# A change to a kernel

A Trainium2 kernel in Tile for eight cores. Each change is traced through the code before it is run; then its result is given, and at the end why.

## The inputs

From the reference program:

~~~python
kernel_name = 'mk_xattn_ffn_d1_seqx_r4_e16a37'
~~~

The reference program's inputs, by name, type and shape, before any split over the cores:

~~~text
x: bfloat16 [128, 128, 256]
ctx_1024: bfloat16 [128, 128, 256]
L0_xattn_wq_w: bfloat16 [256, 256]
L0_xattn_wq_b: bfloat16 [256]
L0_xattn_wk_w: bfloat16 [256, 256]
L0_xattn_wk_b: bfloat16 [256]
L0_xattn_wv_w: bfloat16 [256, 256]
L0_xattn_wv_b: bfloat16 [256]
L0_xattn_wo_w: bfloat16 [256, 256]
L0_xattn_wo_b: bfloat16 [256]
L0_ffn_Wg: bfloat16 [8, 256]
L0_ffn_ln_scale: bfloat16 [8, 256]
L0_ffn_ln_bias: bfloat16 [8, 256]
L0_ffn_W1: bfloat16 [8, 256, 64]
L0_ffn_b1: bfloat16 [8, 64]
L0_ffn_W2: bfloat16 [8, 64, 256]
L0_ffn_b2: bfloat16 [8, 256]
~~~

## The kernel

This version passes the check below.

~~~python
from concourse import mybir
from concourse.bass import MemoryType
from concourse.libnrt import PhysicalAddress, get_dma_mask_from_physical, logical_to_physical_core_id
BF = mybir.dt.bfloat16
F32 = mybir.dt.float32
EN = mybir.EngineType
ALU = mybir.AluOpType
ACTF = mybir.ActivationFunctionType
AX = mybir.AxisListType
C8 = ("core_a", "core_b", "hbm")
EPS = 1e-5
BIG = 1e30
PRE = "L0_xattn_"
FF = "L0_ffn_"
def input_shard_spec():
    return {"x": (C8, None, None), "ctx_1024": (C8, None, None)}
def kernel(tc, ins, outs):
    nc = tc.nc
    out = outs[0]
    x_d, c_d = ins["x"], ins["ctx_1024"]
    V, S, T, G = nc.vector, nc.scalar, nc.tensor, nc.gpsimd
    NG, GB = 8, 2
    GT = GB * 128
    NB = NG * GB
    from contextlib import ExitStack
    with ExitStack() as es:
        cp = es.enter_context(tc.sbuf_pool(name="const", bufs=1))
        wp = es.enter_context(tc.sbuf_pool(name="work", bufs=2))
        ps = es.enter_context(tc.tile_pool(name="psS", bufs=1, space=MemoryType.PSUM))
        po_p = es.enter_context(tc.tile_pool(name="psO", bufs=1, space=MemoryType.PSUM))
        pm = es.enter_context(tc.tile_pool(name="psM", bufs=3, space=MemoryType.PSUM))
        def mm_tile(shape, dt=F32):
            return pm.tile(shape, dt, tag="M", name="pm")
        xg, cg = [None] * NG, [None] * NG
        def load(g):
            cg[g] = cp.tile([128, GB, 256], BF, name=f"c{g}")
            xg[g] = cp.tile([128, GB, 256], BF, name=f"x{g}")
            nc.sync.dma_start(out=xg[g][:], in_=x_d[GB * g : GB * g + GB].rearrange("b t d -> t b d"))
            nc.sync.dma_start(out=cg[g][:], in_=c_d[GB * g : GB * g + GB].rearrange("b t d -> t b d"))
        load(0)
        ident = cp.tile([128, 128], BF, name="ident")
        G.memset(ident[:], 0.0)
        G.affine_select(out=ident[:], in_=ident[:], pattern=[[-1, 128]], compare_op=ALU.not_equal,
                        fill=1.0, base=0, channel_multiplier=1)
        warm = cp.tile([1, 2], F32, name="warm")
        G.memset(warm[:], 0.0)
        S.activation(out=warm[:, 1:2], in_=warm[:, 0:1], func=ACTF.Exp)
        wnat = {}
        for nme in ("wk", "wq", "wv", "wo"):
            w = cp.tile([128, 2, 256], BF, name=nme + "_n")
            nc.scalar.dma_start(out=w[:], in_=ins[f"{PRE}{nme}_w"].rearrange("(k p) d -> p k d", p=128))
            wnat[nme] = w
        w1n = cp.tile([128, 2, 8, 64], BF, name="w1n")
        w2n = cp.tile([128, 4, 256], BF, name="w2n")
        sA = cp.tile([128, 256], BF, name="sA")
        sB = cp.tile([128, 256], BF, name="sB")
        b2p = cp.tile([128, 256], BF, name="b2p")
        bqc = cp.tile([128, 2], BF, name="bqc")
        bvc = cp.tile([128, 2], BF, name="bvc")
        bor = cp.tile([1, 256], BF, name="bor")
        b1r = cp.tile([1, 512], BF, name="b1r")
        nc.sync.dma_start(out=bqc[:], in_=ins[PRE + "wq_b"].rearrange("(k p) -> p k", p=128))
        load(1)
        nc.sync.dma_start(out=bvc[:], in_=ins[PRE + "wv_b"].rearrange("(k p) -> p k", p=128))
        nc.sync.dma_start(out=bor[:], in_=ins[PRE + "wo_b"].rearrange("(o d) -> o d", o=1))
        load(2)
        for k in range(2):
            nc.sync.dma_start(out=w1n[:, k], in_=ins[FF + "W1"][:, 128 * k : 128 * k + 128, :].rearrange("e p h -> p e h"))
        G.memset(sA[:], 0.0)
        G.memset(sB[:], 0.0)
        G.memset(b2p[:], 0.0)
        nc.sync.dma_start(out=sA[0:8, :], in_=ins[FF + "ln_bias"][:, :])
        nc.sync.dma_start(out=sB[0:8, :], in_=ins[FF + "ln_scale"][:, :])
        nc.sync.dma_start(out=sB[32:40, :], in_=ins[FF + "Wg"][:, :])
        nc.sync.dma_start(out=b2p[0:8, :], in_=ins[FF + "b2"][:, :])
        nc.sync.dma_start(out=b1r[:], in_=ins[FF + "b1"].rearrange("(o e) h -> o (e h)", o=1))
        load(3)
        nc.sync.dma_start(out=w2n[:], in_=ins[FF + "W2"].rearrange("e h d -> (e h) d").rearrange("(k p) d -> p k d", p=128))
        for g in range(4, NG):
            load(g)
        mhalf = cp.tile([128, GB], F32, name="mhalf")
        G.memset(mhalf[:], -0.5)
        bot = cp.tile([128, 1], F32, name="bot")
        for j in range(4):
            G.memset(bot[32 * j : 32 * j + 32, :], 1.0)
            G.memset(bot[32 * j : 32 * j + 16, :], 0.0)
        desc = cp.tile([128, GB, 8], F32, name="desc")
        G.iota(desc[:], pattern=[[0, GB], [-1, 8]], base=8, channel_multiplier=0,
               allow_small_or_imprecise_dtypes=True)
        onesr = cp.tile([1, 128], BF, name="onesr")
        G.memset(onesr[:], 1.0)
        selr = cp.tile([1, 128], BF, name="selr")
        G.memset(selr[:], 0.0)
        G.memset(selr[:, 0:8], 1.0)
        mskw = cp.tile([128, 512], F32, name="mskw")
        G.memset(mskw[:], 0.0)
        mv3 = mskw[:].rearrange("p (e h) -> p e h", e=8)
        G.affine_select(out=mv3, in_=mv3, pattern=[[-1, 8], [0, 64]], compare_op=ALU.not_equal,
                        fill=BIG, base=-8, channel_multiplier=1)
        va = [cp.tile([128, GB, 16, 17], BF, name=f"va{i}") for i in range(3)]
        for t in va:
            G.memset(t[:, :, :, 16:17], 1.0)
        ohx = [cp.tile([128, GB, 128], BF, name=f"ohx{i}") for i in range(3)]
        for t in ohx:
            G.memset(t[:], 0.0)
        def wT(nme, eng):
            pt = mm_tile([128, 2, 256], BF)
            for m in range(2):
                for k in range(2):
                    T.transpose(pt[:, m, k * 128 : (k + 1) * 128], wnat[nme][:, k, m * 128 : (m + 1) * 128], ident[:])
            w = cp.tile([128, 2, 256], BF, name=nme + "T")
            (S.copy if eng is S else V.tensor_copy)(out=w[:], in_=pt[:])
            return w
        def trans(src, dst, k, eng):
            pt = mm_tile([128, 2, GT], BF)
            for kk in range(2):
                for b in range(GB):
                    T.transpose(pt[:, kk, b * 128 : (b + 1) * 128], src[:, b, kk * 128 : (kk + 1) * 128], ident[:])
                if kk == 0:
                    yield
            (S.copy if eng is S else V.tensor_copy)(out=dst[:], in_=pt[:])
            yield
        def normalize(src, double, dst, eng):
            st = wp.tile([128, GB, 6], F32, name="st")
            mv = wp.tile([128, GB, 2], F32, name="mv")
            rs = wp.tile([128, GB], F32, name="rs")
            for b in range(GB):
                V.bn_stats(out=st[:, b, :], in_=src[:, b, :])
            for b in range(GB):
                V.bn_aggr(out=mv[:, b, :], in_=st[:, b, :])
            s1, s2 = (1.0 + EPS, EPS * EPS) if double else (1.0, EPS)
            G.tensor_scalar(out=rs[:], in0=mv[:, :, 1], scalar1=s1, scalar2=s2, op0=ALU.mult, op1=ALU.add)
            G.tensor_tensor(out=rs[:], in0=rs[:], in1=mhalf[:], op=ALU.pow)
            for b in range(GB):
                eng.tensor_scalar(out=dst[:, b, :], in0=src[:, b, :], scalar1=mv[:, b, 0:1], scalar2=rs[:, b : b + 1],
                                  op0=ALU.subtract, op1=ALU.mult)
        wts = {}
        qT, qo, kT, xres, cTs, xTs, xns = {}, {}, {}, {}, {}, {}, {}
        bqf = cp.tile([128, 2], F32, name="bqf")
        V.tensor_copy(out=bqf[:], in_=bqc[:])
        def A_pre(g):
            xns[g] = wp.tile([128, GB, 256], BF, name="xn")
            normalize(xg[g], False, xns[g], V)
        def A(g):
            cT = wp.tile([128, 2, GT], BF, name="cT")
            yield from trans(cg[g], cT, 0, S if g else V)
            if g == 0:
                wts["wk"] = wT("wk", S)
                yield
            kT[g] = wp.tile([128, 2, GT], BF, name="kT", bufs=3)
            pk = mm_tile([128, 2, GT])
            for m in range(2):
                for k in range(2):
                    T.matmul(pk[:, m], lhsT=wts["wk"][:, k, m * 128 : (m + 1) * 128], rhs=cT[:, k, :], start=k == 0, stop=k == 1)
            S.copy(out=kT[g][:], in_=pk[:])
            yield
            if g == 0:
                wts["wq"] = wT("wq", S)
                yield
            xT = wp.tile([128, 2, GT], BF, name="xT")
            yield from trans(xns[g], xT, 0, V)
            qT[g] = wp.tile([128, 2, GT], BF, name="qT", bufs=3)
            qo[g] = wp.tile([128, 2, GT], BF, name="qo", bufs=3)
            pq = mm_tile([128, 2, GT])
            for m in range(2):
                for k in range(2):
                    T.matmul(pq[:, m], lhsT=wts["wq"][:, k, m * 128 : (m + 1) * 128], rhs=xT[:, k, :], start=k == 0, stop=k == 1)
            V.tensor_tensor(out=qT[g][:], in0=pq[:], in1=bqf[:].unsqueeze(2).to_broadcast([128, 2, GT]), op=ALU.add)
            V.tensor_scalar(out=qo[g][:], in0=qT[g][:], scalar1=bot[:], scalar2=None, op0=ALU.mult)
            yield
            if g == 0:
                wts["wv"] = wT("wv", S)
                yield
            vt = va[g % 3]
            for b2 in range(GB // 2):
                pv = mm_tile([128, 2, 256])
                for i in range(2):
                    b = 2 * b2 + i
                    for k in range(2):
                        T.matmul(pv[:, i, :], lhsT=cT[:, k, b * 128 : (b + 1) * 128], rhs=wts["wv"][:, k, :], start=k == 0, stop=k == 1)
                S.copy(out=vt[:, 2 * b2 : 2 * b2 + 2, :, 0:16], in_=pv[:].rearrange("p b (h d) -> p b h d", h=16))
                yield
        bo = cp.tile([128, 256], F32, name="bo")
        def prep_o():
            wts["wo"] = wT("wo", S)
            bvb = cp.tile([128, 2, 128], BF, name="bvb")
            G.tensor_copy(out=bvb[:], in_=bvc[:].unsqueeze(2).to_broadcast([128, 2, 128]))
            pb = mm_tile([128, 256])
            for k in range(2):
                T.matmul(pb[:], lhsT=bvb[:, k, :], rhs=wts["wo"][:, k, :], start=k == 0, stop=False)
            T.matmul(pb[:], lhsT=onesr[:], rhs=bor[:], start=False, stop=True)
            S.copy(out=bo[:], in_=pb[:])
            yield
        lnT = cp.tile([128, 2, 2, 128], BF, name="lnT")
        w1s = cp.tile([128, 2, 8, 64], BF, name="w1s")
        em = cp.tile([128, 512], BF, name="em")
        def prep_f():
            pt = mm_tile([128, 2, 2, 128], BF)
            for k in range(2):
                T.transpose(pt[:, 0, k, :], sA[:, k * 128 : (k + 1) * 128], ident[:])
                T.transpose(pt[:, 1, k, :], sB[:, k * 128 : (k + 1) * 128], ident[:])
            S.copy(out=lnT[:], in_=pt[:])
            yield
            for k in range(2):
                G.tensor_tensor(out=w1s[:, k], in0=w1n[:, k], in1=lnT[:, 1, k, 0:8].unsqueeze(2).to_broadcast([128, 8, 64]), op=ALU.mult)
            pr = mm_tile([128, 512])
            for k in range(2):
                T.matmul(pr[:], lhsT=lnT[:, 0, k, :], rhs=w1n[:, k].rearrange("p e h -> p (e h)"), start=k == 0, stop=False)
            T.matmul(pr[:], lhsT=selr[:], rhs=b1r[:], start=False, stop=True)
            V.tensor_tensor(out=em[:], in0=pr[:], in1=mskw[:], op=ALU.add)
            yield
        def mkres(g):
            xres[g] = wp.tile([128, GB, 256], F32, name="xres", bufs=3)
            G.tensor_tensor(out=xres[g][:], in0=xg[g][:], in1=bo[:].unsqueeze(1).to_broadcast([128, GB, 256]), op=ALU.add)
        rec = cp.tile([128, NB, 16], F32, name="rec")
        x1, ans, pts, pos = {}, {}, {}, {}
        exps, gelus = {}, {}
        def scores(n):
            g, b = divmod(n, GB)
            bs = slice(b * 128, (b + 1) * 128)
            sp = [ps.tile([128, 2, 4, 128], F32, tag=f"S{hx}", name="sp") for hx in range(2)]
            for m in range(2):
                for p in range(2):
                    for j in range(4):
                        r = slice(32 * j, 32 * j + (32 if p else 16))
                        q = qo[g] if p else qT[g]
                        T.matmul(sp[j // 2][:, j % 2, 2 * m + p, :], lhsT=kT[g][r, m, bs], rhs=q[r, m, bs], start=True, stop=True,
                                 tile_position=(32 * j, 0))
            pts[n] = []
            for hx in range(2):
                pt = wp.tile([128, 2, 4, 128], BF, name=f"pt{hx}")
                e = S.activation(out=pt[:], in_=sp[hx][:], func=ACTF.Exp, scale=0.25)
                exps.setdefault(g, []).append(e)
                pts[n].append(pt)
        def av(n, hx):
            g, b = divmod(n, GB)
            if hx == 0:
                pos[n] = po_p.tile([128, 16, 17], F32, tag="O", name="po")
            for si in range(2):
                for mp in range(4):
                    h = (mp // 2) * 8 + 2 * (2 * hx + si) + mp % 2
                    T.matmul(pos[n][:, h, :], lhsT=pts[n][hx][:, si, mp, :], rhs=va[g % 3][:, b, h, :], start=True, stop=True)
            if hx == 1:
                if b == 0:
                    ans[g] = wp.tile([128, GB, 256], BF, name="an")
                rb = rec[:, n, :]
                V.reciprocal(out=rb, in_=pos[n][:, :, 16])
                V.tensor_tensor(out=ans[g][:, b, :].rearrange("p (h d) -> p h d", h=16), in0=pos[n][:, :, 0:16],
                                in1=rb.unsqueeze(2).to_broadcast([128, 16, 16]), op=ALU.mult)
        hTs, oTs, obs, hids = {}, {}, {}, {}
        def W(g):
            anT = wp.tile([128, 2, GT], BF, name="anT")
            yield from trans(ans[g], anT, 0, V)
            x1[g] = wp.tile([128, GB, 256], BF, name="x1", bufs=8)
            for b2 in range(GB // 2):
                pw = mm_tile([128, 2, 256])
                for i in range(2):
                    b = 2 * b2 + i
                    for k in range(2):
                        T.matmul(pw[:, i, :], lhsT=anT[:, k, b * 128 : (b + 1) * 128], rhs=wts["wo"][:, k, :], start=k == 0, stop=k == 1)
                V.tensor_tensor(out=x1[g][:, 2 * b2 : 2 * b2 + 2, :], in0=pw[:], in1=xres[g][:, 2 * b2 : 2 * b2 + 2, :], op=ALU.add)
                yield
            xh = wp.tile([128, GB, 256], BF, name="xh")
            normalize(x1[g], True, xh, V)
            yield
            yield
            hT = hTs[g] = wp.tile([128, 2, GT], BF, name="hT", bufs=6)
            yield from trans(xh, hT, 0, V)
            pl = mm_tile([128, GB, 8])
            for b in range(GB):
                for k in range(2):
                    T.matmul(pl[:, b, :], lhsT=hT[:, k, b * 128 : (b + 1) * 128], rhs=lnT[:, 1, k, 32:40], start=k == 0, stop=k == 1)
            mx = wp.tile([128, GB], F32, name="mx")
            eq = wp.tile([128, GB, 8], F32, name="eq")
            V.tensor_reduce(out=mx[:], in_=pl[:], axis=AX.X, op=ALU.max)
            V.tensor_tensor(out=eq[:], in0=pl[:], in1=mx[:].unsqueeze(2).to_broadcast([128, GB, 8]), op=ALU.is_ge)
            V.tensor_tensor(out=eq[:], in0=eq[:], in1=desc[:], op=ALU.mult)
            V.tensor_reduce(out=mx[:], in_=eq[:], axis=AX.X, op=ALU.max)
            oh = wp.tile([128, GB, 8], F32, name="oh")
            V.tensor_tensor(out=oh[:], in0=eq[:], in1=mx[:].unsqueeze(2).to_broadcast([128, GB, 8]), op=ALU.is_equal)
            ox = ohx[g % 3]
            V.tensor_copy(out=ox[:, :, 0:8], in_=oh[:])
            V.tensor_scalar(out=ox[:, :, 8:16], in0=oh[:], scalar1=-1.0, scalar2=None, op0=ALU.add)
            yield
            yield
            po = mm_tile([128, GT], BF)
            for b in range(GB):
                T.transpose(po[:, b * 128 : (b + 1) * 128], ox[:, b], ident[:])
            oT = oTs[g] = wp.tile([128, GT], BF, name="oT", bufs=6)
            V.tensor_copy(out=oT[:], in_=po[:])
            yield
        def F1(g):
            hid = hids[g] = wp.tile([128, 4, GT], BF, name="hid", bufs=3)
            ph = ps.tile([128, 4, GT], F32, tag=f"S{g % 2}", name="ph")
            gelus[g] = []
            for mt in range(4):
                T.matmul(ph[:, mt, :], lhsT=em[:, mt * 128 : (mt + 1) * 128], rhs=oTs[g][:], start=True, stop=False)
                for k in range(2):
                    T.matmul(ph[:, mt, :], lhsT=w1s[:, k].rearrange("p e h -> p (e h)")[:, mt * 128 : (mt + 1) * 128], rhs=hTs[g][:, k, :], start=False, stop=k == 1)
                if mt == 1:
                    yield
            gelus[g].append(S.activation(out=hid[:], in_=ph[:], func=ACTF.Gelu))
            yield
        def F2(g):
            ob = wp.tile([128, GB, 256], BF, name="ob", bufs=8)
            obs[g] = ob
            for b2 in range(GB // 2):
                pf = mm_tile([128, 2, 256])
                for i in range(2):
                    b = 2 * b2 + i
                    bs = slice(b * 128, (b + 1) * 128)
                    T.matmul(pf[:, i, :], lhsT=oTs[g][:, bs], rhs=b2p[:], start=True, stop=False)
                    for kt in range(4):
                        T.matmul(pf[:, i, :], lhsT=hids[g][:, kt, bs], rhs=w2n[:, kt, :], start=False, stop=kt == 3)
                    yield
                V.tensor_tensor(out=ob[:, 2 * b2 : 2 * b2 + 2, :], in0=pf[:], in1=x1[g][:, 2 * b2 : 2 * b2 + 2, :], op=ALU.add)
            send(g)
        big = cp.tile([128, 7, NB, 256], BF, name="big")
        es.enter_context(nc.named_scope("main"))
        cc = es.enter_context(tc.collective(replica_groups=[list(range(8))], shared_outs=[big[:]], sems=NG))
        def send(g):
            gs = slice(GB * g, GB * g + GB)
            for arm in tc.SwitchCoreId([EN.Pool, EN.SP]):
                r = arm.logical % 8
                base = arm.logical - r
                if r == 0:
                    tot = 0
                    for rr in range(1, 8):
                        pp = logical_to_physical_core_id(base + rr, arm.node_id_4, trn_type="TRN2")
                        tot += bin(get_dma_mask_from_physical(pp, arm.pa.phys)).count("1")
                    if g == 0:
                        cc.wait_entry_barrier(synchronizes=[big[:]])
                    nc.sync.dma_start(out=out[gs].rearrange("b t d -> t b d"), in_=obs[g][:])
                    cc.wait_inc(cc.sems[g], tot, acquire=[big[:, :, gs, :]])
                    for rr in range(1, 8):
                        o = NB * rr + GB * g
                        nc.sync.dma_start(out=out[o : o + GB].rearrange("b t d -> t b d"), in_=big[:, rr - 1, gs, :])
                else:
                    tp = logical_to_physical_core_id(base, arm.node_id_4, trn_type="TRN2")
                    pa = PhysicalAddress.from_phys(tp, node_id=arm.node_id_4)
                    cc.remote_dma(big[:, r - 1, gs, :], obs[g][:], remote_sem=cc.sems[g], pid=pa.pnc, routing_id=pa.rid,
                                  dma_engine_mask=get_dma_mask_from_physical(arm.pa.phys, tp))
        def after(a, b):
            tc.add_manual_dep(a.ins, b.ins.name,
                              mybir.DependencyInfo(mybir.DependencyClass.NoSync, mybir.DependencyReason.DATA), reason="table order")
        def run(*gens):
            for gen in gens:
                for _ in gen:
                    pass
        def chain(*gens):
            for gen in gens:
                yield from gen
        def mix(*gens):
            gens = list(gens)
            while gens:
                for gen in list(gens):
                    if next(gen, "end") == "end":
                        gens.remove(gen)
                    else:
                        yield
        def steps(ns, filler, per):
            def take(k):
                for _ in range(k):
                    if next(filler, "end") == "end":
                        return
            for n in ns:
                scores(n)
                last_av()
                take(per)
                av(n, 0)
                pend.append(n)
                take(per)
            for _ in filler:
                pass
        pend = []
        def last_av():
            if pend:
                av(pend.pop(), 1)
        def grp(g, *gens, per=4):
            if g + 2 < NG:
                A_pre(g + 2)
            if g + 1 < NG:
                mkres(g + 1)
            parts = [A(g + 1)] if g + 1 < NG else []
            steps(range(GB * g, GB * g + GB), mix(*parts, *gens), per)
        A_pre(0)
        run(A(0), prep_o())
        A_pre(1)
        mkres(0)
        grp(0, prep_f())
        for g in range(1, 5):
            grp(g, W(g - 1))
        last_av()
        run(mix(chain(F1(0), F1(1)), W(4)))
        run(mix(chain(F1(2), F1(3)), chain(F2(0), F2(1))))
        after(gelus[0][0], exps[4][-1])
        grp(5, chain(F2(2), F2(3)))
        grp(6, W(5))
        grp(7, W(6))
        after(exps[5][0], gelus[3][-1])
        last_av()
        run(mix(chain(F1(4), F1(5), F2(4), F1(6), F2(5), F2(6)), W(7)))
        run(F1(7), F2(7))
        after(gelus[4][0], exps[7][-1])
~~~

## The check

Each version is built for the chip and then run in the instruction-level simulator with its race detector on. The run must end, and the outputs must be finite and agree with the reference within bounds. A version can fail by a data race, a semaphore race, a deadlock, NaN or inf, wrong values, a read of memory that it has not written, or a refusal by the build. The simulator fills memory that was never written with NaN and refuses most reads of bytes that still belong to an earlier tile. Tile gives a tile its slot at its first write; tiles of one tag take their slots in the order in which the code first writes them, while other ready work may be reordered; a deadlock over slots is found when the kernel is built. The race detector takes semaphore waits and drains, with what follows from them, as order. Queue order serves between TensorE's matmuls and transposes, except in the row-tile case below; on another engine it does not order a compute instruction's write after an earlier compute instruction's read, whatever the distance. It also counts as data races, when nothing orders them, two engines on one PSUM bank and 32-partition quadrant, reads included; two matmuls from different row tiles of one tiling mode into one bank and quadrant; and two Pool instructions in which different Q7 cores both read or both write the same 16 partitions, the cores being counted from each operand's start partition. A wait on an engine's compute instruction covers its earlier compute instructions. Most reads of SBUF or PSUM bytes last written under another tensor's name are refused, padding included.

## Change 1, to the kernel above

~~~diff
--- before.py
+++ after.py
@@ -97,92 +97,36 @@
         mv3 = mskw[:].rearrange("p (e h) -> p e h", e=8)
         G.affine_select(out=mv3, in_=mv3, pattern=[[-1, 8], [0, 64]], compare_op=ALU.not_equal,
                         fill=BIG, base=-8, channel_multiplier=1)
-        va = [cp.tile([128, GB, 16, 17], BF, name=f"va{i}") for i in range(3)]
+        va = [cp.tile([128, GB, 16, 17], BF, name=f"va{i}") for i in range(4)]
         for t in va:
             G.memset(t[:, :, :, 16:17], 1.0)
         ohx = [cp.tile([128, GB, 128], BF, name=f"ohx{i}") for i in range(3)]
         for t in ohx:
             G.memset(t[:], 0.0)
+        wts, kT, qT, qo, cTs, xTs, xns, xres = {}, {}, {}, {}, {}, {}, {}, {}
+        x1, ans, pts, pos, anTs, xhs, mvs, rss, hTs, oTs, obs, hids = {}, {}, {}, {}, {}, {}, {}, {}, {}, {}, {}, {}
+        bqf = cp.tile([128, 2], F32, name="bqf")
+        rec = cp.tile([128, NB, 16], F32, name="rec")
+        bo = cp.tile([128, 256], F32, name="bo")
+        lnT = cp.tile([128, 2, 2, 128], BF, name="lnT")
+        w1s = cp.tile([128, 2, 8, 64], BF, name="w1s")
+        em = cp.tile([128, 512], BF, name="em")
+        def copy(eng, **kw):
+            (S.copy if eng is S else V.tensor_copy)(**kw)
         def wT(nme, eng):
             pt = mm_tile([128, 2, 256], BF)
             for m in range(2):
                 for k in range(2):
                     T.transpose(pt[:, m, k * 128 : (k + 1) * 128], wnat[nme][:, k, m * 128 : (m + 1) * 128], ident[:])
-            w = cp.tile([128, 2, 256], BF, name=nme + "T")
-            (S.copy if eng is S else V.tensor_copy)(out=w[:], in_=pt[:])
-            return w
-        def trans(src, dst, k, eng):
+            w = wts[nme] = cp.tile([128, 2, 256], BF, name=nme + "T")
+            copy(eng, out=w[:], in_=pt[:])
+        def trans(src, dst, eng):
             pt = mm_tile([128, 2, GT], BF)
             for kk in range(2):
                 for b in range(GB):
                     T.transpose(pt[:, kk, b * 128 : (b + 1) * 128], src[:, b, kk * 128 : (kk + 1) * 128], ident[:])
-                if kk == 0:
-                    yield
-            (S.copy if eng is S else V.tensor_copy)(out=dst[:], in_=pt[:])
-            yield
-        def normalize(src, double, dst, eng):
-            st = wp.tile([128, GB, 6], F32, name="st")
-            mv = wp.tile([128, GB, 2], F32, name="mv")
-            rs = wp.tile([128, GB], F32, name="rs")
-            for b in range(GB):
-                V.bn_stats(out=st[:, b, :], in_=src[:, b, :])
-            for b in range(GB):
-                V.bn_aggr(out=mv[:, b, :], in_=st[:, b, :])
-            s1, s2 = (1.0 + EPS, EPS * EPS) if double else (1.0, EPS)
-            G.tensor_scalar(out=rs[:], in0=mv[:, :, 1], scalar1=s1, scalar2=s2, op0=ALU.mult, op1=ALU.add)
-            G.tensor_tensor(out=rs[:], in0=rs[:], in1=mhalf[:], op=ALU.pow)
-            for b in range(GB):
-                eng.tensor_scalar(out=dst[:, b, :], in0=src[:, b, :], scalar1=mv[:, b, 0:1], scalar2=rs[:, b : b + 1],
-                                  op0=ALU.subtract, op1=ALU.mult)
-        wts = {}
-        qT, qo, kT, xres, cTs, xTs, xns = {}, {}, {}, {}, {}, {}, {}
-        bqf = cp.tile([128, 2], F32, name="bqf")
-        V.tensor_copy(out=bqf[:], in_=bqc[:])
-        def A_pre(g):
-            xns[g] = wp.tile([128, GB, 256], BF, name="xn")
-            normalize(xg[g], False, xns[g], V)
-        def A(g):
-            cT = wp.tile([128, 2, GT], BF, name="cT")
-            yield from trans(cg[g], cT, 0, S if g else V)
-            if g == 0:
-                wts["wk"] = wT("wk", S)
-                yield
-            kT[g] = wp.tile([128, 2, GT], BF, name="kT", bufs=3)
-            pk = mm_tile([128, 2, GT])
-            for m in range(2):
-                for k in range(2):
-                    T.matmul(pk[:, m], lhsT=wts["wk"][:, k, m * 128 : (m + 1) * 128], rhs=cT[:, k, :], start=k == 0, stop=k == 1)
-            S.copy(out=kT[g][:], in_=pk[:])
-            yield
-            if g == 0:
-                wts["wq"] = wT("wq", S)
-                yield
-            xT = wp.tile([128, 2, GT], BF, name="xT")
-            yield from trans(xns[g], xT, 0, V)
-            qT[g] = wp.tile([128, 2, GT], BF, name="qT", bufs=3)
-            qo[g] = wp.tile([128, 2, GT], BF, name="qo", bufs=3)
-            pq = mm_tile([128, 2, GT])
-            for m in range(2):
-                for k in range(2):
-                    T.matmul(pq[:, m], lhsT=wts["wq"][:, k, m * 128 : (m + 1) * 128], rhs=xT[:, k, :], start=k == 0, stop=k == 1)
-            V.tensor_tensor(out=qT[g][:], in0=pq[:], in1=bqf[:].unsqueeze(2).to_broadcast([128, 2, GT]), op=ALU.add)
-            V.tensor_scalar(out=qo[g][:], in0=qT[g][:], scalar1=bot[:], scalar2=None, op0=ALU.mult)
-            yield
-            if g == 0:
-                wts["wv"] = wT("wv", S)
-                yield
-            vt = va[g % 3]
-            for b2 in range(GB // 2):
-                pv = mm_tile([128, 2, 256])
-                for i in range(2):
-                    b = 2 * b2 + i
-                    for k in range(2):
-                        T.matmul(pv[:, i, :], lhsT=cT[:, k, b * 128 : (b + 1) * 128], rhs=wts["wv"][:, k, :], start=k == 0, stop=k == 1)
-                S.copy(out=vt[:, 2 * b2 : 2 * b2 + 2, :, 0:16], in_=pv[:].rearrange("p b (h d) -> p b h d", h=16))
-                yield
-        bo = cp.tile([128, 256], F32, name="bo")
+            copy(eng, out=dst[:], in_=pt[:])
         def prep_o():
-            wts["wo"] = wT("wo", S)
             bvb = cp.tile([128, 2, 128], BF, name="bvb")
             G.tensor_copy(out=bvb[:], in_=bvc[:].unsqueeze(2).to_broadcast([128, 2, 128]))
             pb = mm_tile([128, 256])
@@ -190,56 +134,97 @@
                 T.matmul(pb[:], lhsT=bvb[:, k, :], rhs=wts["wo"][:, k, :], start=k == 0, stop=False)
             T.matmul(pb[:], lhsT=onesr[:], rhs=bor[:], start=False, stop=True)
             S.copy(out=bo[:], in_=pb[:])
-            yield
-        lnT = cp.tile([128, 2, 2, 128], BF, name="lnT")
-        w1s = cp.tile([128, 2, 8, 64], BF, name="w1s")
-        em = cp.tile([128, 512], BF, name="em")
-        def prep_f():
+        def prep_f1():
             pt = mm_tile([128, 2, 2, 128], BF)
             for k in range(2):
                 T.transpose(pt[:, 0, k, :], sA[:, k * 128 : (k + 1) * 128], ident[:])
                 T.transpose(pt[:, 1, k, :], sB[:, k * 128 : (k + 1) * 128], ident[:])
             S.copy(out=lnT[:], in_=pt[:])
-            yield
             for k in range(2):
                 G.tensor_tensor(out=w1s[:, k], in0=w1n[:, k], in1=lnT[:, 1, k, 0:8].unsqueeze(2).to_broadcast([128, 8, 64]), op=ALU.mult)
+        def prep_f2():
             pr = mm_tile([128, 512])
             for k in range(2):
                 T.matmul(pr[:], lhsT=lnT[:, 0, k, :], rhs=w1n[:, k].rearrange("p e h -> p (e h)"), start=k == 0, stop=False)
             T.matmul(pr[:], lhsT=selr[:], rhs=b1r[:], start=False, stop=True)
             V.tensor_tensor(out=em[:], in0=pr[:], in1=mskw[:], op=ALU.add)
-            yield
+        def stats(key, src):
+            st = wp.tile([128, GB, 6], F32, name="st")
+            mvs[key] = wp.tile([128, GB, 2], F32, name="mv", bufs=6)
+            for b in range(GB):
+                V.bn_stats(out=st[:, b, :], in_=src[:, b, :])
+            for b in range(GB):
+                V.bn_aggr(out=mvs[key][:, b, :], in_=st[:, b, :])
+        def rstd(key, double):
+            rs = rss[key] = wp.tile([128, GB], F32, name="rs", bufs=6)
+            s1, s2 = (1.0 + EPS, EPS * EPS) if double else (1.0, EPS)
+            G.tensor_scalar(out=rs[:], in0=mvs[key][:, :, 1], scalar1=s1, scalar2=s2, op0=ALU.mult, op1=ALU.add)
+            G.tensor_tensor(out=rs[:], in0=rs[:], in1=mhalf[:], op=ALU.pow)
+        def apply(key, src, dst, eng):
+            for b in range(GB):
+                eng.tensor_scalar(out=dst[:, b, :], in0=src[:, b, :], scalar1=mvs[key][:, b, 0:1], scalar2=rss[key][:, b : b + 1],
+                                  op0=ALU.subtract, op1=ALU.mult)
+        def A_ln(g, eng):
+            stats(("a", g), xg[g])
+            rstd(("a", g), False)
+            xns[g] = wp.tile([128, GB, 256], BF, name="xn", bufs=4)
+            apply(("a", g), xg[g], xns[g], eng)
+        def A_ct(g):
+            cTs[g] = wp.tile([128, 2, GT], BF, name="cT", bufs=3)
+            trans(cg[g], cTs[g], S)
+        def A_k(g):
+            kT[g] = wp.tile([128, 2, GT], BF, name="kT", bufs=3)
+            pk = mm_tile([128, 2, GT])
+            for m in range(2):
+                for k in range(2):
+                    T.matmul(pk[:, m], lhsT=wts["wk"][:, k, m * 128 : (m + 1) * 128], rhs=cTs[g][:, k, :], start=k == 0, stop=k == 1)
+            S.copy(out=kT[g][:], in_=pk[:])
+        def A_xt(g, eng):
+            xTs[g] = wp.tile([128, 2, GT], BF, name="xT", bufs=3)
+            trans(xns[g], xTs[g], eng)
+        def A_q(g):
+            qT[g] = wp.tile([128, 2, GT], BF, name="qT", bufs=3)
+            qo[g] = wp.tile([128, 2, GT], BF, name="qo", bufs=3)
+            pq = mm_tile([128, 2, GT])
+            for m in range(2):
+                for k in range(2):
+                    T.matmul(pq[:, m], lhsT=wts["wq"][:, k, m * 128 : (m + 1) * 128], rhs=xTs[g][:, k, :], start=k == 0, stop=k == 1)
+            V.tensor_tensor(out=qT[g][:], in0=pq[:], in1=bqf[:].unsqueeze(2).to_broadcast([128, 2, GT]), op=ALU.add)
+            V.tensor_scalar(out=qo[g][:], in0=qT[g][:], scalar1=bot[:], scalar2=None, op0=ALU.mult)
+        def A_v(g):
+            pv = mm_tile([128, 2, 256])
+            for b in range(GB):
+                for k in range(2):
+                    T.matmul(pv[:, b, :], lhsT=cTs[g][:, k, b * 128 : (b + 1) * 128], rhs=wts["wv"][:, k, :], start=k == 0, stop=k == 1)
+            S.copy(out=va[g % 4][:, :, :, 0:16], in_=pv[:].rearrange("p b (h d) -> p b h d", h=16))
         def mkres(g):
             xres[g] = wp.tile([128, GB, 256], F32, name="xres", bufs=3)
             G.tensor_tensor(out=xres[g][:], in0=xg[g][:], in1=bo[:].unsqueeze(1).to_broadcast([128, GB, 256]), op=ALU.add)
-        rec = cp.tile([128, NB, 16], F32, name="rec")
-        x1, ans, pts, pos = {}, {}, {}, {}
         exps, gelus = {}, {}
-        def scores(n):
+        def scores(r):
+            n, hx = divmod(r, 2)
             g, b = divmod(n, GB)
             bs = slice(b * 128, (b + 1) * 128)
-            sp = [ps.tile([128, 2, 4, 128], F32, tag=f"S{hx}", name="sp") for hx in range(2)]
+            sp = ps.tile([128, 2, 4, 128], F32, tag=f"S{hx}", name="sp")
             for m in range(2):
                 for p in range(2):
-                    for j in range(4):
-                        r = slice(32 * j, 32 * j + (32 if p else 16))
+                    for i in range(2):
+                        j = 2 * hx + i
+                        rw = slice(32 * j, 32 * j + (32 if p else 16))
                         q = qo[g] if p else qT[g]
-                        T.matmul(sp[j // 2][:, j % 2, 2 * m + p, :], lhsT=kT[g][r, m, bs], rhs=q[r, m, bs], start=True, stop=True,
+                        T.matmul(sp[:, i, 2 * m + p, :], lhsT=kT[g][rw, m, bs], rhs=q[rw, m, bs], start=True, stop=True,
                                  tile_position=(32 * j, 0))
-            pts[n] = []
-            for hx in range(2):
-                pt = wp.tile([128, 2, 4, 128], BF, name=f"pt{hx}")
-                e = S.activation(out=pt[:], in_=sp[hx][:], func=ACTF.Exp, scale=0.25)
-                exps.setdefault(g, []).append(e)
-                pts[n].append(pt)
-        def av(n, hx):
+            pts[r] = wp.tile([128, 2, 4, 128], BF, name="pt", bufs=3)
+            exps[r] = S.activation(out=pts[r][:], in_=sp[:], func=ACTF.Exp, scale=0.25)
+        def av(r):
+            n, hx = divmod(r, 2)
             g, b = divmod(n, GB)
             if hx == 0:
                 pos[n] = po_p.tile([128, 16, 17], F32, tag="O", name="po")
             for si in range(2):
                 for mp in range(4):
                     h = (mp // 2) * 8 + 2 * (2 * hx + si) + mp % 2
-                    T.matmul(pos[n][:, h, :], lhsT=pts[n][hx][:, si, mp, :], rhs=va[g % 3][:, b, h, :], start=True, stop=True)
+                    T.matmul(pos[n][:, h, :], lhsT=pts[r][:, si, mp, :], rhs=va[g % 4][:, b, h, :], start=True, stop=True)
             if hx == 1:
                 if b == 0:
                     ans[g] = wp.tile([128, GB, 256], BF, name="an")
@@ -247,29 +232,29 @@
                 V.reciprocal(out=rb, in_=pos[n][:, :, 16])
                 V.tensor_tensor(out=ans[g][:, b, :].rearrange("p (h d) -> p h d", h=16), in0=pos[n][:, :, 0:16],
                                 in1=rb.unsqueeze(2).to_broadcast([128, 16, 16]), op=ALU.mult)
-        hTs, oTs, obs, hids = {}, {}, {}, {}
-        def W(g):
-            anT = wp.tile([128, 2, GT], BF, name="anT")
-            yield from trans(ans[g], anT, 0, V)
+        def W_t(g):
+            anTs[g] = wp.tile([128, 2, GT], BF, name="anT")
+            trans(ans[g], anTs[g], V)
+        def W_o(g):
             x1[g] = wp.tile([128, GB, 256], BF, name="x1", bufs=8)
-            for b2 in range(GB // 2):
-                pw = mm_tile([128, 2, 256])
-                for i in range(2):
-                    b = 2 * b2 + i
-                    for k in range(2):
-                        T.matmul(pw[:, i, :], lhsT=anT[:, k, b * 128 : (b + 1) * 128], rhs=wts["wo"][:, k, :], start=k == 0, stop=k == 1)
-                V.tensor_tensor(out=x1[g][:, 2 * b2 : 2 * b2 + 2, :], in0=pw[:], in1=xres[g][:, 2 * b2 : 2 * b2 + 2, :], op=ALU.add)
-                yield
-            xh = wp.tile([128, GB, 256], BF, name="xh")
-            normalize(x1[g], True, xh, V)
-            yield
-            yield
-            hT = hTs[g] = wp.tile([128, 2, GT], BF, name="hT", bufs=6)
-            yield from trans(xh, hT, 0, V)
+            pw = mm_tile([128, 2, 256])
+            for b in range(GB):
+                for k in range(2):
+                    T.matmul(pw[:, b, :], lhsT=anTs[g][:, k, b * 128 : (b + 1) * 128], rhs=wts["wo"][:, k, :], start=k == 0, stop=k == 1)
+            V.tensor_tensor(out=x1[g][:], in0=pw[:], in1=xres[g][:], op=ALU.add)
+            stats(("w", g), x1[g])
+            rstd(("w", g), True)
+        def W_a(g):
+            xhs[g] = wp.tile([128, GB, 256], BF, name="xh")
+            apply(("w", g), x1[g], xhs[g], V)
+        def W_h(g):
+            hTs[g] = wp.tile([128, 2, GT], BF, name="hT", bufs=6)
+            trans(xhs[g], hTs[g], V)
+        def W_r(g):
             pl = mm_tile([128, GB, 8])
             for b in range(GB):
                 for k in range(2):
-                    T.matmul(pl[:, b, :], lhsT=hT[:, k, b * 128 : (b + 1) * 128], rhs=lnT[:, 1, k, 32:40], start=k == 0, stop=k == 1)
+                    T.matmul(pl[:, b, :], lhsT=hTs[g][:, k, b * 128 : (b + 1) * 128], rhs=lnT[:, 1, k, 32:40], start=k == 0, stop=k == 1)
             mx = wp.tile([128, GB], F32, name="mx")
             eq = wp.tile([128, GB, 8], F32, name="eq")
             V.tensor_reduce(out=mx[:], in_=pl[:], axis=AX.X, op=ALU.max)
@@ -281,40 +266,34 @@
             ox = ohx[g % 3]
             V.tensor_copy(out=ox[:, :, 0:8], in_=oh[:])
             V.tensor_scalar(out=ox[:, :, 8:16], in0=oh[:], scalar1=-1.0, scalar2=None, op0=ALU.add)
-            yield
-            yield
+        def W_x(g):
             po = mm_tile([128, GT], BF)
             for b in range(GB):
-                T.transpose(po[:, b * 128 : (b + 1) * 128], ox[:, b], ident[:])
+                T.transpose(po[:, b * 128 : (b + 1) * 128], ohx[g % 3][:, b], ident[:])
             oT = oTs[g] = wp.tile([128, GT], BF, name="oT", bufs=6)
             V.tensor_copy(out=oT[:], in_=po[:])
-            yield
+        nf = [0]
         def F1(g):
             hid = hids[g] = wp.tile([128, 4, GT], BF, name="hid", bufs=3)
-            ph = ps.tile([128, 4, GT], F32, tag=f"S{g % 2}", name="ph")
-            gelus[g] = []
+            ph = ps.tile([128, 4, GT], F32, tag=f"S{nf[0] % 2}", name="ph")
+            nf[0] += 1
             for mt in range(4):
                 T.matmul(ph[:, mt, :], lhsT=em[:, mt * 128 : (mt + 1) * 128], rhs=oTs[g][:], start=True, stop=False)
                 for k in range(2):
                     T.matmul(ph[:, mt, :], lhsT=w1s[:, k].rearrange("p e h -> p (e h)")[:, mt * 128 : (mt + 1) * 128], rhs=hTs[g][:, k, :], start=False, stop=k == 1)
-                if mt == 1:
-                    yield
-            gelus[g].append(S.activation(out=hid[:], in_=ph[:], func=ACTF.Gelu))
-            yield
-        def F2(g):
-            ob = wp.tile([128, GB, 256], BF, name="ob", bufs=8)
-            obs[g] = ob
-            for b2 in range(GB // 2):
-                pf = mm_tile([128, 2, 256])
-                for i in range(2):
-                    b = 2 * b2 + i
-                    bs = slice(b * 128, (b + 1) * 128)
-                    T.matmul(pf[:, i, :], lhsT=oTs[g][:, bs], rhs=b2p[:], start=True, stop=False)
-                    for kt in range(4):
-                        T.matmul(pf[:, i, :], lhsT=hids[g][:, kt, bs], rhs=w2n[:, kt, :], start=False, stop=kt == 3)
-                    yield
-                V.tensor_tensor(out=ob[:, 2 * b2 : 2 * b2 + 2, :], in0=pf[:], in1=x1[g][:, 2 * b2 : 2 * b2 + 2, :], op=ALU.add)
-            send(g)
+            gelus[g] = S.activation(out=hid[:], in_=ph[:], func=ACTF.Gelu)
+        pfs = {}
+        def F2(g, b):
+            if b == 0:
+                pfs[g] = mm_tile([128, GB, 256])
+            bs = slice(b * 128, (b + 1) * 128)
+            T.matmul(pfs[g][:, b, :], lhsT=oTs[g][:, bs], rhs=b2p[:], start=True, stop=False)
+            for kt in range(4):
+                T.matmul(pfs[g][:, b, :], lhsT=hids[g][:, kt, bs], rhs=w2n[:, kt, :], start=False, stop=kt == 3)
+            if b == GB - 1:
+                obs[g] = wp.tile([128, GB, 256], BF, name="ob", bufs=8)
+                V.tensor_tensor(out=obs[g][:], in0=pfs[g][:], in1=x1[g][:], op=ALU.add)
+                send(g)
         big = cp.tile([128, 7, NB, 256], BF, name="big")
         es.enter_context(nc.named_scope("main"))
         cc = es.enter_context(tc.collective(replica_groups=[list(range(8))], shared_outs=[big[:]], sems=NG))
@@ -340,65 +319,79 @@
                     pa = PhysicalAddress.from_phys(tp, node_id=arm.node_id_4)
                     cc.remote_dma(big[:, r - 1, gs, :], obs[g][:], remote_sem=cc.sems[g], pid=pa.pnc, routing_id=pa.rid,
                                   dma_engine_mask=get_dma_mask_from_physical(arm.pa.phys, tp))
-        def after(a, b):
-            tc.add_manual_dep(a.ins, b.ins.name,
-                              mybir.DependencyInfo(mybir.DependencyClass.NoSync, mybir.DependencyReason.DATA), reason="table order")
-        def run(*gens):
-            for gen in gens:
-                for _ in gen:
-                    pass
-        def chain(*gens):
-            for gen in gens:
-                yield from gen
-        def mix(*gens):
-            gens = list(gens)
-            while gens:
-                for gen in list(gens):
-                    if next(gen, "end") == "end":
-                        gens.remove(gen)
-                    else:
-                        yield
-        def steps(ns, filler, per):
-            def take(k):
-                for _ in range(k):
-                    if next(filler, "end") == "end":
-                        return
-            for n in ns:
-                scores(n)
-                last_av()
-                take(per)
-                av(n, 0)
-                pend.append(n)
-                take(per)
-            for _ in filler:
-                pass
-        pend = []
-        def last_av():
-            if pend:
-                av(pend.pop(), 1)
-        def grp(g, *gens, per=4):
+        NR = 2 * NB
+        plan = {r: [] for r in range(-1, NR + 1)}
+        def at(r, fn, *args):
+            plan[min(max(r, 0), NR)].append((fn, args))
+        for g in range(NG):
+            q = 4 * g
+            if g >= 1:
+                at(q - 4, A_ct, g)
+                at(q - 4, A_xt, g, S)
+                at(q - 3, A_k, g)
+                at(q - 2, A_q, g)
+                at(q - 1, A_v, g)
+            at(q + 1, mkres, g)
             if g + 2 < NG:
-                A_pre(g + 2)
-            if g + 1 < NG:
-                mkres(g + 1)
-            parts = [A(g + 1)] if g + 1 < NG else []
-            steps(range(GB * g, GB * g + GB), mix(*parts, *gens), per)
-        A_pre(0)
-        run(A(0), prep_o())
-        A_pre(1)
-        mkres(0)
-        grp(0, prep_f())
-        for g in range(1, 5):
-            grp(g, W(g - 1))
-        last_av()
-        run(mix(chain(F1(0), F1(1)), W(4)))
-        run(mix(chain(F1(2), F1(3)), chain(F2(0), F2(1))))
-        after(gelus[0][0], exps[4][-1])
-        grp(5, chain(F2(2), F2(3)))
-        grp(6, W(5))
-        grp(7, W(6))
-        after(exps[5][0], gelus[3][-1])
-        last_av()
-        run(mix(chain(F1(4), F1(5), F2(4), F1(6), F2(5), F2(6)), W(7)))
-        run(F1(7), F2(7))
-        after(gelus[4][0], exps[7][-1])
+                at(q, A_ln, g + 2, G)
+            if g < NG - 1:
+                at(q + 5, W_t, g)
+                at(q + 6, W_o, g)
+            if g < NG - 2:
+                at(q + 8, W_a, g)
+                at(q + 9, W_h, g)
+                at(q + 11, W_r, g)
+                at(q + 12, W_x, g)
+        at(1, wT, "wo", S)
+        at(2, prep_o)
+        at(3, prep_f1)
+        at(5, prep_f2)
+        for r0, g0 in ((20, 0), (28, 2)):
+            for i in range(2):
+                for b in range(GB):
+                    at(r0 + 2 * i + b, F2, g0 + i, b)
+        with tc.manual_schedule(engines={EN.PE, EN.Activation, EN.DVE, EN.Pool}):
+            V.tensor_copy(out=bqf[:], in_=bqc[:])
+            A_ln(0, V)
+            wT("wk", S)
+            A_ct(0)
+            wT("wq", S)
+            A_k(0)
+            A_xt(0, V)
+            A_q(0)
+            wT("wv", S)
+            A_v(0)
+            A_ln(1, V)
+            for r in range(NR):
+                if r in (20, 28):
+                    F1((r - 20) // 4)
+                    F1((r - 20) // 4 + 1)
+                scores(r)
+                for fn, args in plan[r]:
+                    fn(*args)
+                if r:
+                    av(r - 1)
+            av(NR - 1)
+            W_t(NG - 1)
+            for fn, args in plan[NR]:
+                fn(*args)
+            W_a(6)
+            W_o(7)
+            F1(4)
+            W_h(6)
+            W_a(7)
+            F1(5)
+            F2(4, 0)
+            F2(4, 1)
+            W_r(6)
+            W_h(7)
+            F2(5, 0)
+            W_x(6)
+            W_r(7)
+            F2(5, 1)
+            F1(6)
+            W_x(7)
+            F1(7)
+            for g in (6, 7):
+                for b in range(GB):
+                    F2(g, b)
~~~

### Trace

1. The hunks, in the diff's order.
 - `va` grows from 3 to 4 SBUF tiles.
 - `bqf`, `rec`, `bo`, `lnT`, `w1s` and `em` are created earlier. These are `tile()` calls only.
 - `wT` and `trans` lose their yields. `prep_o` no longer builds `wo`. `prep_f` splits in two.
 - `normalize` becomes `stats`, `rstd` and `apply`; `mv` and `rs` get 6 slots.
 - `A` becomes `A_ln`, `A_ct`, `A_k`, `A_xt`, `A_q` and `A_v`; `xn` gets 4 slots, `cT` and `xT` get 3.
 - `scores` and `av` work per half, with tag `S{hx}` and a single `pt` tag of 3 slots.
 - `W` becomes `W_t` to `W_x`; `F1` alternates S0/S1 through `nf`; `F2` is split per b and holds `pfs[g]` between calls.
 - The generators and the `after` edges go; a `plan` table and `tc.manual_schedule` over PE, Activation, DVE and Pool replace them.

2. PSUM. `sp` is [128,2,4,128] F32, 4 KiB per partition, so 2 banks per tag and 4 banks for S0 and S1. `po` takes 1088 bytes, one bank, and the three "M" slots take one bank each, 8 in all. Do row tiles share a bank in the new `scores`? With hx=0, j is 0 and 1, and `sp[:, i, 2 * m + p, :]` puts i=0 in bytes 0 to 2047 and i=1 in 2048 to 4095. Each row tile has its own bank, and hx=1 repeats this for j=2,3 in the other tag. The Trainium skill's PSUM page makes same-bank writes from different row tiles the hazard; no two share a bank here.

3. S0/S1 across `F1`. At r=20, `F1(0)` takes S0 and `F1(1)` takes S1 before `scores(20)`. `sp(18)` and `sp(19)` were read by exps issued earlier in program order. `scores(20)` then waits for the Gelu of `F1(0)`, which is already issued. At r=28 `nf` is 2 and the same pairing holds. No cycle.

4. `pt`, 3 slots: `pts[r]` is written at r and read by `av(r)` in trip r+1 (or after the loop for r=31). At most two are live.

5. The "M" slots with `pfs` held. `F2(0,0)` is last in plan[20]. plan[21] holds, in g order, `W_h(3)`, `W_t(4)`, `mkres(5)`, `A_k(6)`, then `F2(0,1)`. Three M tiles come between. Can `A_k(6)` wait for the slot held by `pfs[0]`? Slots come from a free pool, and the tile of `W_h(3)` is freed by its vector copy, which does not depend on `F2(0,1)`. Under that allocation no cycle closes. At r=29 only `W_h(5)` and `W_t(6)` intervene, and in the tail only `W_x(6)` and `W_r(7)`.

6. `A` stages. For g=1, q=4: `A_ct` and `A_xt` at r=0, `A_k` at 1, `A_q` at 2, `A_v` at 3, before `scores(4)`. `A_xt(1)` reads `xns[1]`, written by `A_ln(1, V)` before the loop. For g=2, `A_ln(2, G)` is at r=0 and `A_xt(2)` at r=4. For g=7, `A_ln` is at r=20, `A_xt` at 24, `A_v` at 27, before `scores(28)`. Pool's `tensor_scalar` reads and writes SBUF only, so the PSUM ban does not touch it.

7. `va[g % 4]`: `A_v(4)` at r=15 overwrites `va[0]`; `av(3)`, the last reader for g=0, ran in trip 4. Ordered by the tracked tile and long past.

8. `W` stages. `av(4g+3)` runs in trip 4g+4, so `ans[g]` is complete before `W_t(g)` at 4g+5. `W_x(1)` is at r=16, before `F1(1)` at 20. `W_x(3)` at 24 precedes `F1(3)` at 28. `W_x(5)` at 32 falls in plan[NR], before `F1(5)`. `lnT` is written by `prep_f1` at r=3 and first read at r=5 by `prep_f2`. `em` is written at 5 and read at 20. All of these have their writer first.

9. `bo` and `wo` need the same question: who writes them before the first read? Creation is `bo = cp.tile([128, 256], F32, name="bo")`, which writes nothing. The only writer is in `prep_o`: `S.copy(out=bo[:], in_=pb[:])`. The only reader is in `mkres`: `in1=bo[:].unsqueeze(1).to_broadcast([128, GB, 256])`. The placements are `at(q + 1, mkres, g)` and `at(2, prep_o)`.

10. Running the plan by hand: g=0 gives q=0, so `mkres(0)` goes to `plan[min(max(1, 0), 32)]`, which is plan[1]. `prep_o` goes to plan[2]. The prelude before the loop calls `A_ln`, `wT`, `A_ct`, `A_k`, `A_xt`, `A_q`, `A_v`; none writes `bo`. In trip r=0, plan[0] holds `A_ln(2, G)`, `A_ct(1)` and `A_xt(1)`. In trip r=1, plan[1] holds `mkres(0)`, `A_k(1)` and `wT("wo")`. So the Pool add of `mkres(0)` is traced with `bo` unwritten; `wts["wo"]`, from which `bo` is made, does not even exist yet.

11. Could a dependency put the write first? Dependencies come from tile access history in code order. For `mkres(0)` there is no earlier write, so no read-after-write edge exists; the later `S.copy` can only get a write-after-read edge behind the add, the opposite order. In the old code `run(A(0), prep_o())` stood ahead of `mkres(0)`, so the removed sequence held the order that is now missing. `mkres(1)` at r=5 reads `bo` after `prep_o`, so only group 0 is hit.

12. The manifestation. A tile gets its slot at its first write, so at `mkres(0)` the tile `bo` has no written bytes and no slot. If it were simulated, the bytes would be NaN. The read itself comes before any spread. Its exact form in the builder is not printed.

13. Forecast. The slot, bank and ordering checks close; the `pfs` hold in step 5 is the only other delicate place, and the free pool closes it. The read of `bo` one trip before its only write is certain on every schedule. The expected failure is a read of memory never written, with a NaN or a slot stall as less likely labels for the same fault.

Verdict before the run: it reads memory that it has not written, or goes out of bounds (chance of passing: 4 in 100).

### Result

The version read memory that it had not written, or went out of bounds.

~~~text
concourse.bass_interp.WorkerFailure: Worker process crashed during simulation: 1 (exit code 1), 2 (exit code 1), 3 (exit code 1), 4 (exit code 1), 5 (exit code 1), 6 (exit code 1), 7 (exit code 1), 8 (exit code 1)
Worker 1 raised RuntimeError: Attempt to read data for sbuf tensor bo_219 (id: 52) accessed memory that's uninitialized
(The other workers' errors are in this exception's `raised`, and on stderr.)
~~~

## Trying a fix

Steps 9 to 11 found this fault. The message's sbuf tensor `bo_219` is `bo`: `mkres(0)` in plan[1] reads it before `prep_o` in plan[2] writes it. Moving `mkres` to `q + 3` puts every call after that write and before `W_o(g)` at `q + 6`.

~~~diff
--- before.py
+++ after.py
@@ -332,5 +332,5 @@
                 at(q - 2, A_q, g)
                 at(q - 1, A_v, g)
-            at(q + 1, mkres, g)
+            at(q + 3, mkres, g)
             if g + 2 < NG:
                 at(q, A_ln, g + 2, G)
~~~

`mkres(0)` now runs at r=3, after `prep_o` at r=2, and `xres[0]` is first read at r=6. Each `xres` tile lives from 4g+3 to 4g+6, or into the tail for g=7, so three slots suffice. `mkres(7)` lands in plan[31], still inside the loop. No other read before its write shows in the plan. The first run stopped early, so a later race, above all around the sends, could have stayed hidden. Chance of passing: 88 in 100.

The patched version passed the check.

The run confirms that the new place of `mkres` closes the fault and that no second fault lay behind it in the simulator; the patched version was not run on a chip. The patch cures the fault: the add now waits for a real writer. It gives up two trips of slack between `mkres` and `W_o`. Moving `wT("wo")` and `prep_o` ahead of `mkres(0)` would be another place to mend, untried.

## Why change 1 failed

The deciding rule is the check's own: a version can fail by a read of memory that it has not written. A `tile()` call writes nothing, and a read-after-write dependency needs a writer that is traced before the reader.

The earlier kernel was protected by order: `run(A(0), prep_o())` stood before `mkres(0)`.

A chip would be harmed too (not run): by the code, `xres[0]` takes whatever lay in `bo`'s bytes, and group 0's `x1` inherits it on every core.

The trace in hindsight. Steps 9 and 10 decided it, by placing `mkres(0)` in plan[1] and the sole writer in plan[2]; step 11 rightly denied a rescuing dependency.

Step 1 is false in "`wT` and `trans` lose their yields": the old `wT` had no yield. It returned `w` and now stores it in `wts[nme]`. Also, `A_ln` comes from the old `A_pre`, not from `A`.

Step 8 is false in saying that `lnT` is first read at r=5 by `prep_f2`: the Pool multiply in `prep_f1`, with `in1=lnT[:, 1, k, 0:8]`, already reads it at r=3. That read follows the `S.copy` into `lnT`, so the step's conclusion that the writer comes first still holds.

Step 12's "no slot" did not stop the build: the build ended, and the simulator met the read in an SBUF tensor. That also rules out step 13's "slot stall" and "NaN" as first failures.

Step 5 left the `pfs` hold to an allocation that it only assumed. The patched version keeps the hold, with the same three M tiles in plan[21], and passes, so no deadlock over slots arises there.

To carry over. When straight-line code becomes a table of numbered trips, place each tile's first writer and its first reader in that table, for the first group above all. Tracked dependencies cannot put a read behind a write that is traced after it; they can only hold that write behind the read.
